# A change to a kernel

A Trainium2 kernel in Tile. Each change is traced through the code before it is run; then its result is given, and at the end why.

## The inputs

From the reference program:

~~~python
kernel_name = 'mk_xattn_ffn_d1_seqx_r2_db2d44'
~~~

The reference program's inputs, by name, type and shape:

~~~text
x: float32 [32, 512, 512]
ctx_1024: float32 [32, 512, 512]
L0_xattn_Wq: float32 [512, 512]
L0_xattn_bq: float32 [512]
L0_xattn_Wk: float32 [512, 512]
L0_xattn_bk: float32 [512]
L0_xattn_Wv: float32 [512, 512]
L0_xattn_bv: float32 [512]
L0_ffn_gate_weight: float32 [8, 512]
L0_ffn_ln_gamma: float32 [512]
L0_ffn_ln_beta: float32 [512]
L0_ffn_wi: float32 [8, 512, 2048]
L0_ffn_wo: float32 [8, 2048, 512]
L0_ffn_conf_w1: float32 [256, 512]
L0_ffn_conf_b1: float32 [256]
L0_ffn_conf_w2: float32 [1, 256]
L0_ffn_conf_b2: float32 [1]
L0_ffn_comp_w: float32 [1, 512]
L0_ffn_comp_b: float32 [1]
~~~

## The kernel

This version passes the check below. Parts that the changes do not touch are left out, as marked.

~~~python
import heapq
from contextlib import ExitStack
import numpy as np
import concourse.bass as bass
import concourse.tile as tile
from concourse import mybir
from concourse._compat import with_exitstack
from concourse.masks import make_identity
F32 = mybir.dt.float32
I32 = mybir.dt.int32
AF = mybir.ActivationFunctionType
ALU = mybir.AluOpType
AX = mybir.AxisListType
P = 128
B, S, D = 32, 512, 512
E, I = 8, 2048
CAP = 1024
TC = S // P
DC = D // P
IC = I // P
EPS = 1e-5
FILTER0 = float(np.exp(4.5j * np.arctan(np.log(1e-10))).real)
UNFILLED = float(1 << 20)
def _constants():
# ... lines 25 to 54 left out
    def parts(even, odd):
        even = even[0:P].reshape(P, 2, 2, P // 2).transpose(0, 2, 1, 3).reshape(P, 1, 2 * P)
        return np.concatenate([even, odd.reshape(2, P, 2 * P).transpose(1, 0, 2)], axis=1)
# ... lines 58 to 67 left out
    return {"fwd": f(fwd), "fwdq": f(fwdq), "inv": f(inv), "wave": f(wave)}, float(gain)
def _bc(ap, shape):
    return ap.to_broadcast(shape)
@with_exitstack
def tile_xattn_ffn(ctx: ExitStack, tc: tile.TileContext, a: dict, gain: float):
# ... lines 73 to 75 left out
    const = ctx.enter_context(tc.tile_pool(name="const", bufs=1))
    dram = ctx.enter_context(tc.tile_pool(name="dram", bufs=1, space=bass.MemoryType.DRAM))
    tokbuf = dram.tile([n_tok, D], F32, name="tokbuf")
    meta = [dram.tile([n_slot, 2], I32, name=f"meta{t}") for t in range(TC)]
    ident = const.tile([P, P], F32, name="ident")
    make_identity(nc, ident)
    gamma = const.tile([P, DC], F32, name="gamma")
    nc.sync.dma_start(gamma, a["gamma"])
    beta = const.tile([P, DC], F32, name="beta")
    nc.sync.dma_start(beta, a["beta"])
    marks = attention_and_routing(tc, a, gain, ident, gamma, beta, tokbuf, meta)
    experts(tc, a, ident, gamma, beta, tokbuf, meta, marks)
class Timeline:
    def __init__(self):
        self.heap, self.count = [], 0
    def at(self, t, f, *args):
        heapq.heappush(self.heap, (t, self.count, f, args))
        self.count += 1
    def steps(self, t, dt, gen):
        def step():
            for _ in gen:
                yield dt
        self.at(t, step)
    def run(self):
        while self.heap:
            t, _, f, args = heapq.heappop(self.heap)
            more = f if hasattr(f, "__next__") else f(*args)
            if f is not next and hasattr(more, "__next__"):
                wait = next(more, None)
                if wait is not None:
                    self.at(t + wait, more)
def in_order(tc, first):
    last = {}
    for ins in list(tc.nc.cur_bb.bb.instructions)[first:]:
        prev = last.get(ins.engine)
        if prev is not None:
            tc.add_manual_dep(
                ins, prev,
                mybir.DependencyInfo(mybir.DependencyClass.NoSync, mybir.DependencyReason.DATA),
                reason="planned order",
            )
        last[ins.engine] = ins.name
def rsqrt(nc, pool, x, n, name, most, tag):
    y = pool.tile([P, n], F32, tag=f"rs_y{tag}", bufs=1 + (tag == "n"), name=f"rs_{name}", padded_shape=[P, most])
    bits = pool.tile([P, n], I32, tag=f"rs_i{tag}", bufs=1 + (tag == "n"), name=f"rsi_{name}", padded_shape=[P, most])
    nc.vector.tensor_scalar(bits, x.bitcast(I32), 1, None, ALU.logical_shift_right)
    yield y
    nc.vector.tensor_scalar(y.bitcast(I32), bits, -1.0, float(0x5F3759DF), ALU.mult, ALU.add)
    yield y
    t = pool.tile([P, n], F32, tag=f"rs_t{tag}", bufs=1 + (tag == "n"), name=f"rst_{name}", padded_shape=[P, most])
    for _ in range(3):
        nc.vector.tensor_tensor(t, y, y, ALU.mult)
        yield y
        nc.vector.scalar_tensor_tensor(t, t, -0.5, x, ALU.mult, ALU.mult)
        yield y
        nc.vector.scalar_tensor_tensor(y, t, 1.5, y, ALU.add, ALU.mult)
        yield y
def exp(nc, pool, x, n, name, most):
    tile1 = lambda tag, dt: pool.tile([P, n], dt, tag=tag, name=f"{tag}_{name}", padded_shape=[P, most], bufs=1)
    ki, k, r, e, two = (
        tile1(t, d) for t, d in (("ex_i", I32), ("ex_k", F32), ("ex_r", F32), ("ex_e", F32), ("ex_2", I32))
    )
# ... lines 138 to 156 left out
def attention_and_routing(tc, a, gain, ident, gamma, beta, tokbuf, meta):
    nc = tc.nc
    x_in, ctx_in = a["x"], a["ctx"]
    H = TC // 2
    HS = S // 2
    L = P + 1
    Q = P // DC
    first = len(nc.cur_bb.bb.instructions)
    plan = Timeline()
    at, steps = plan.at, plan.steps
    ROW = 61.0
    base = [0.0] + [53.1 + ROW * b for b in range(B + 2)]
    end = base[B]
    marks = {}
    with ExitStack() as es:
        pool = lambda name, bufs, **kw: es.enter_context(tc.tile_pool(name=name, bufs=bufs, **kw))
# ... lines 173 to 179 left out
        prodp = pool("prodp", 1)
# ... lines 181 to 183 left out
        tokp = pool("tokp", 1)
        xzp = pool("xzp", 2)
        nyp = pool("nyp", 2)
        sm = pool("sm", 2)
# ... lines 188 to 192 left out
        tt = nc.vector.tensor_tensor
        tok_rows = lambda ap: ap.rearrange("(t p) d -> p t d", p=P)
        rows = lambda ap: ap.rearrange("(c p) n -> p c n", p=P)
        w = [{} for _ in range(B)]
        nmean, vsum, fac, off = (wp.tile([P, B, TC], F32, name=n) for n in ("nmean", "vsum", "fac", "off"))
        wave = wp.tile([P, TC], F32, name="wave")
        fwd = fwdp.tile([P, 1 + H, 2 * P], F32, name="fwd")
        fwdq = fwdp.tile([P, 1 + H, 2 * P], F32, name="fwdq")
        inv = wp.tile([P, 2, P + HS], F32, name="inv")
        wt = {n: wtp.tile([P, DC, D], F32, name=f"w{n}") for n in "kvq"}
        bias = dr.tile([3, 4, HS], F32, name="bias", bufs=1)
        plain = {}
        gate = wp.tile([P, DC, Q], F32, name="gate")
        four = wp.tile([P, E], F32, name="four")
        ones = wp.tile([P, P], F32, name="ones")
        tri = wp.tile([P, P], F32, name="tri")
        iota8 = wp.tile([P, TC, E], F32, name="iota8")
        iota8m = wp.tile([P, TC, E], F32, name="iota8m")
        itok = wp.tile([P, TC], F32, name="itok")
        empty = wp.tile([P, E * CAP // P, 2], I32, name="empty")
        before = [None] * (B + 1)
        def load_weight(n):
            p, tag = {"k": (resp, "r"), "v": (resp, "r"), "q": (tokp, "tok")}[n]
            plain[n] = p.tile([P, DC, D], F32, tag=tag, name=f"w{n}_plain")
            nc.sync.dma_start(plain[n], rows(a[f"w{n}"]))
        def turn_weight(n, h, copy):
            copy(
                wt[n][:, :, h * HS : (h + 1) * HS].rearrange("p c (f j) -> p c f j", j=2),
                plain[n].rearrange("p c (j h f) -> p c h f j", j=2, h=2)[:, :, h],
            )
        def offsets():
            plain = prodp.tile([1, 3, D], F32, tag="pb", name="bias_plain")
# ... lines 225 to 227 left out
            t = prodp.tile([1, 3, 4, HS], F32, tag="pa", name="bias_blocks")
# ... lines 229 to 237 left out
        def small_tables():
# ... lines 239 to 253 left out
            before[0] = sm.tile([P, TC + 1, E], F32, tag="before", name="before_0", bufs=2)
            nc.vector.memset(before[0][:, 0, :], 0.0)
        def load_stats(b):
            p, tag = (tokp, "tokT") if b == 1 else (xsp, "xs")
            w[b]["xs"] = p.tile([P, TC, D], F32, tag=tag, name=f"xs_{b}")
            nc.sync.dma_start(w[b]["xs"], tok_rows(x_in[b]))
        def stats(b, t0, t1):
            def sums(t):
                if t == 0:
                    w[b]["total"] = sm.tile([P, TC], F32, tag="total", name=f"total_{b}")
                x = w[b]["xs"][:, t, :]
                nc.scalar.activation(x, x, AF.Identity, accum_out=w[b]["total"][:, t : t + 1])
            def squares(t):
                x = w[b]["xs"][:, t, :]
                nc.scalar.activation(
                    x, x, AF.Square, bias=nmean[:, b, t : t + 1], accum_out=vsum[:, b, t : t + 1]
                )
# ... lines 271 to 274 left out
        def first_stats(t):
            if "mx" not in w[0]:
                w[0]["mx"] = sm.tile([P, TC, 2], F32, tag="mv", name="mx")
            mv = w[0]["mx"]
            st = sm.tile([P, 6], F32, tag="bnst", name=f"bx_{t}")
            nc.vector.bn_stats(st, w[0]["xs"][:, t, :])
            nc.vector.bn_aggr(mv[:, t, :], st)
            if t == TC - 1:
                nc.vector.tensor_scalar(nmean[:, 0, :], mv[:, :, 0], -1.0, None, ALU.mult)
                nc.vector.tensor_scalar(vsum[:, 0, :], mv[:, :, 1], float(D), None, ALU.mult)
        def factors(b0, b1):
            n = (b1 - b0) * TC
            most = 10 * TC
            flat = lambda ap: ap[:, b0:b1, :].rearrange("p b t -> p (b t)")
            tile1 = lambda tag: sm.tile([P, n], F32, tag=tag, name=f"{tag}_{b0}", padded_shape=[P, most], bufs=1)
            v, nm = flat(vsum), flat(nmean)
            arg = sm.tile([P, 2 * n], F32, tag="fa", name=f"fa_{b0}", padded_shape=[P, 2 * most], bufs=1)
            nc.vector.tensor_scalar(arg[:, 0:n], v, 1.0 / D, EPS, ALU.mult, ALU.add)
            yield
            nc.vector.tensor_scalar(arg[:, n:], v, 1e-30, None, ALU.add)
            yield
            for r in rsqrt(nc, sm, arg, 2 * n, f"f{b0}", 2 * most, "f"):
                yield
            rs, zr = r[:, 0:n], r[:, n : 2 * n]
            s0 = tile1("s")
            nc.vector.scalar_tensor_tensor(s0, v, -1.0, zr, ALU.mult, ALU.mult)
            yield
            tt(s0, s0, rs, ALU.mult)
            yield
            for s in exp(nc, sm, s0, n, f"{b0}", most):
                yield
            nc.vector.tensor_scalar(s, s, 1.0, None, ALU.add)
            yield
            nc.vector.reciprocal(s, s)
            yield
            u = tile1("u")
            for _ in range(10):
                nc.vector.tensor_scalar(u, s, -1.0, 1.0, ALU.mult, ALU.add)
                yield
                nc.vector.scalar_tensor_tensor(s, s, 3.9, u, ALU.mult, ALU.mult)
                yield
            nc.vector.tensor_scalar(s, s, -0.5, 0.1, ALU.add, ALU.mult)
            yield
            nc.vector.scalar_tensor_tensor(s, s, 1.0, rs, ALU.add, ALU.mult)
            yield
            shape = [P, b1 - b0, TC]
            tt(fac[:, b0:b1, :], s.rearrange("p (b t) -> p b t", t=TC), _bc(wave.unsqueeze(1), shape), ALU.mult)
            yield
            nc.gpsimd.tensor_tensor(flat(off), flat(fac), nm, ALU.mult)
            yield
        def load(b, n, src):
            w[b][n] = inp.tile([P, TC, D], F32, tag=n, name=f"{n}_{b}")
            nc.sync.dma_start(w[b][n], tok_rows(src[b]))
        def fold(b, n, tag, i, eng=nc.gpsimd):
            if i == 0:
                w[b][tag] = foldp.tile([P, 2, H, D], F32, tag=tag, name=f"{tag}_{b}")
            src, to = w[b][n], w[b][tag]
            out, l, r, op = (
                (to[:, 1], src[:, 0:H, :], src[:, H:TC, :], ALU.subtract),
                (src[:, 0:H, :], src[:, 0:H, :], src[:, H:TC, :], ALU.add),
                (to[:, 0, 0, :], src[:, 0, :], src[:, 1, :], ALU.add),
                (to[:, 0, 1, :], src[:, 0, :], src[:, 1, :], ALU.subtract),
            )[i]
            eng.tensor_tensor(out, l, r, op)
        def scale(b, t):
            x = w[b]["x"][:, t, :]
            nc.scalar.activation(
                x, x, AF.Identity, bias=off[:, b, t : t + 1], scale=fac[:, b, t : t + 1]
            )
        def forward(b, src, table, tag, t):
            def mm(dc):
                if dc == 0:
                    w[b][tag] = fp.tile([P, DC, S], F32, tag=tag, name=f"{tag}_{b}")
                w[b]["ps", tag, dc] = ps = ps_f.tile([P, S], F32, tag="psf", name=f"ps_{tag}_{b}_{dc}")
                even = ps[:, 0:HS].rearrange("p (r q f) -> p q r f", r=2, q=2)
                for i in range(H):
                    nc.tensor.matmul(
                        ps[:, HS:], w[b][src][:, 1, i, dc * P : (dc + 1) * P], table[:, 1 + i, :],
                        start=(i == 0), stop=(i == H - 1),
                    )
                for q in range(2):
                    nc.tensor.matmul(
                        even[:, q], w[b][src][:, 0, q, dc * P : (dc + 1) * P],
                        table[:, 0, q * P : (q + 1) * P].rearrange("p (r f) -> p r f", r=2),
                        start=True, stop=True,
                    )
            for dc in range(DC):
                at(t + 1.31 * dc, mm, dc)
                at(t + 1.31 * (dc + 1) + 0.05, lambda dc=dc: nc.scalar.copy(w[b][tag][:, dc, :], w[b]["ps", tag, dc]))
        def project(b, n, c, t0, t1, t_blk):
# ... lines 365 to 368 left out
            def mm(ri):
                if ri == 0:
                    w[b][key] = ps_p.tile([P, 2, D], F32, tag="psp", name=f"pp_{n}_{b}_{c}")
                for dc in range(DC):
                    lo = (c * 2 + ri) * P
                    nc.tensor.matmul(
                        w[b][key][:, ri, :], w[b][f][:, dc, lo : lo + P], wt[n][:, dc, :],
                        start=(dc == 0), stop=(dc == DC - 1),
                    )
            def nyquist():
                if "ny" not in w[b]:
                    w[b]["ny"] = nyp.tile([1, 3, D], F32, tag="ny", name=f"ny_{b}", bufs=1)
                nc.scalar.copy(w[b]["ny"][:, i, :], w[b][key][0:1, 1, :])
            def no_imaginary():
                row = w[b][key][0:1, 1, :]
                nc.scalar.activation(row, row, AF.Copy, scale=0.0)
            def halves():
                w[b]["xz", n, c] = xzp.tile([P, 2, HS], F32, tag="xz", name=f"xz_{n}_{b}_{c}")
                nc.scalar.copy(w[b]["xz", n, c][:, ::-1, :], w[b][key][:, :, HS:])
            def block(part, op):
                if ("blk", c) not in w[b]:
                    w[b]["blk", c] = blkp.tile(
                        [P, 3, 4, 2 * (P if c else L)], F32, tag=f"blk{c}", name=f"blk{c}_{b}"
                    )
                tt(blk()[:, part, 0 : 2 * P], w[b][key][:, :, 0:HS], w[b]["xz", n, c], op)
# ... lines 394 to 402 left out
        def nyquist_lanes(b, lo, hi, t, t_blk):
            n = hi - lo
            def out():
                w[b]["nyid", lo] = dr.tile([n, D], F32, tag=f"nyid{n}", name=f"nyid_{b}_{lo}")
                nc.sync.dma_start(
                    w[b]["nyid", lo].rearrange("n d -> (n d)").unsqueeze(0),
                    w[b]["ny"][:, lo:hi, :].rearrange("o n d -> o (n d)"),
                )
            def back():
                w[b]["nyi", lo] = nyp.tile([P, n, 2, 2], F32, tag="nyi", name=f"nyi_{b}_{lo}", padded_shape=[P, 3, 2, 2])
                with nc.allow_non_contiguous_dma(reason="one row"):
                    nc.sync.dma_start(
                        w[b]["nyi", lo], w[b]["nyid", lo].rearrange("n (h f j) -> f n h j", h=2, j=2)
                    )
            def offset():
                nc.gpsimd.dma_start(
                    w[b]["blk", 0][0:1, lo:hi, :, 0 : 2 * P], bias[lo:hi].unsqueeze(0), accum_op=ALU.add
                )
            def spread():
                lane = w[b]["nyi", lo]
                b5 = w[b]["blk", 0][:, lo:hi].rearrange("p n (r q) x -> p n r q x", r=2)[:, :, :, :, 2 * P :]
                nc.gpsimd.tensor_copy(b5[:, :, :, 0, :], lane)
                nc.gpsimd.tensor_copy(b5[:, :, 0, 1, :], lane[:, :, 0, :])
                nc.gpsimd.tensor_scalar(b5[:, :, 1, 1, :], lane[:, :, 1, :], -1.0, None, ALU.mult)
# ... lines 427 to 430 left out
        def matrix_product(b, c, second):
# ... lines 432 to 437 left out
            ab = [
                prodp.tile([P, 16 * L], F32, tag=tag, name=f"{tag}_{name}")[:, 0 : 16 * n].rearrange(
# ... lines 440 to 466 left out
            o = blkp.tile([P, 8 * L], F32, tag="prod", name=f"o_{name}", bufs=2)
# ... lines 468 to 474 left out
        def components(b, c):
            if c == 0:
                w[b]["y"] = yp.tile([P, 2, 2, D], F32, tag="y", name=f"y_{b}")
            o5 = w[b]["o", c].rearrange("p (r q) (f j) -> p r q j f", r=2, j=2)
            if c == 0:
                lane = w[b]["nyo"] = nyp.tile([P, 2, 2], F32, tag="nyo", name=f"nyo_{b}")
# ... lines 481 to 490 left out
        def nyquist_row(b, t):
            def out():
                w[b]["nyod"] = dr.tile([P, 4], F32, tag="nyod", name=f"nyod_{b}")
                nc.sync.dma_start(w[b]["nyod"], w[b]["nyo"].rearrange("p j h -> p (j h)"))
            def back():
                with nc.allow_non_contiguous_dma(reason="one row"):
                    marks["row"] = nc.sync.dma_start(
                        w[b]["y"][0:1, 0, 1, :].rearrange("o (g f) -> o g f", f=P),
                        w[b]["nyod"].rearrange("f (o g) -> o g f", o=1),
                    )
            at(t, out)
            at(t + 2.1, back)
        def inverse_even(b):
            for q in range(2):
                w[b]["ps", q] = ps_f.tile([P, D], F32, tag="psf", name=f"even_{b}_{q}")
            for ri in range(2):
                for q in range(2):
                    k = slice(q * P // 2, (q + 1) * P // 2)
                    nc.tensor.matmul(
                        w[b]["ps", q], inv[k, ri, 0:P], w[b]["y"][k, 0, ri, :], start=(ri == 0), stop=(ri == 1)
                    )
        def second(b):
            w[b]["r"] = resp.tile([P, TC, D], F32, tag="r", name=f"r_{b}")
            nc.scalar.copy(w[b]["r"][:, 1, :], w[b]["ps", 1])
        def even(b, t):
            r = w[b]["r"]
            tt(r[:, t, :], w[b]["ps", 0], r[:, 1, :], (ALU.add, ALU.subtract)[t])
        def inverse_odd(b, t):
            w[b]["ps", t] = ps = ps_f.tile([P, D], F32, tag="psf", name=f"odd_{b}_{t}")
            for ri in range(2):
                nc.tensor.matmul(
                    ps, inv[:, ri, (1 + t) * P : (2 + t) * P], w[b]["y"][:, 1, ri, :], start=(ri == 0), stop=(ri == 1)
                )
        def odd(b, t, h, last=False):
            r = w[b]["r"]
            part = r[:, (h if last else 0) * H + t, :]
            tt(r[:, h * H + t, :], part, w[b]["ps", t], (ALU.add, ALU.subtract)[h])
        def add_input(b):
            nc.gpsimd.dma_start(w[b]["r"], tok_rows(x_in[b]), accum_op=ALU.add)
        def residual(b, t_even, t_odd, t_input):
            at(t_even, inverse_even, b)
            at(t_even + 1.85, second, b)
            at(t_even + 2.55, even, b, 0)
            at(t_even + 3.15, even, b, 1)
            for t in range(H):
                at(t_odd + 1.75 * t, inverse_odd, b, t)
                at(t_odd + 1.75 * (t + 1) + 0.1, odd, b, t, 1)
                at(t_odd + 1.75 * (t + 1) + 0.7, odd, b, t, 0)
            at(t_input, add_input, b)
        def residual_last(b, t_even, t_odd):
            def copy(t):
                r = w[b]["r"]
                nc.scalar.copy(r[:, H + t, :], r[:, t, :])
            at(t_even, inverse_even, b)
            at(t_even + 1.85, second, b)
            for t in range(H):
                at(t_even + 2.55 + 0.6 * t, even, b, t)
                at(t_even + 3.2 + 0.7 * t, copy, t)
                at(t_odd + 1.75 * t, inverse_odd, b, t)
                s = t_odd + 1.75 * (t + 1) + 0.1
                at(s, odd, b, t, 0, True)
                at(s + 0.6, odd, b, t, 1, True)
                at(s + 1.2, bn, b, t)
                at(s + 1.9, bn, b, H + t)
            at(t_even + 4.7, add_input, b)
        def bn(b, t):
            if "mv" not in w[b]:
                w[b]["mv"] = sm.tile([P, TC, 2], F32, tag="mv", name=f"mv_{b}")
            st = sm.tile([P, 6], F32, tag="bnst", name=f"bn_{b}_{t}")
            nc.vector.bn_stats(st, w[b]["r"][:, t, :])
            nc.vector.bn_aggr(w[b]["mv"][:, t, :], st)
        def norms(b):
            mv = w[b]["mv"]
            arg = sm.tile([P, 2, TC], F32, tag="na", name=f"na_{b}")
            nc.vector.tensor_scalar(arg[:, 0, :], mv[:, :, 1], EPS, None, ALU.add)
            yield
            nc.vector.scalar_tensor_tensor(arg[:, 1, :], arg[:, 0, :], EPS, mv[:, :, 1], ALU.mult, ALU.add)
            yield
            for r in rsqrt(nc, sm, arg.rearrange("p a t -> p (a t)"), 2 * TC, f"n{b}", 2 * TC, "n"):
                yield
            r = r.rearrange("p (a t) -> p a t", a=2)
            w[b]["rs"] = r[:, 1, :]
            w[b]["nm"] = nm = sm.tile([P, 2, TC], F32, tag="nb", name=f"nb_{b}")
            marks["norms"] = nc.vector.scalar_tensor_tensor(
                nm, r, -1.0, _bc(mv[:, :, 0].unsqueeze(1), [P, 2, TC]), ALU.mult, ALU.mult
            )
            yield
            w[b]["one"] = one = sm.tile([P, TC], F32, tag="n1", name=f"n1_{b}")
            nc.gpsimd.tensor_scalar(one, r[:, 0, :], 1.0, None, ALU.add)
            yield
        def token(b, t):
            if t == 0:
                w[b]["tok"] = tokp.tile([P, TC, D], F32, tag="tok", name=f"tok_{b}")
            nc.scalar.activation(
                w[b]["tok"][:, t, :], w[b]["r"][:, t, :], AF.Identity,
                bias=w[b]["nm"][:, 1, t : t + 1], scale=w[b]["rs"][:, t : t + 1],
            )
        def result(b, t):
            r = w[b]["r"][:, t, :]
            nc.scalar.activation(
                r, r, AF.Identity, bias=w[b]["nm"][:, 0, t : t + 1], scale=w[b]["one"][:, t : t + 1]
            )
        def store(b, to, n):
            marks[n, b] = nc.sync.dma_start(tok_rows(to[b * S : (b + 1) * S, :]), w[b][n])
        def transposes(b, dc, ts, psum=None):
            if "tokT" not in w[b]:
                w[b]["tokT"] = tokp.tile([P, DC, S], F32, tag="tokT", name=f"tokT_{b}")
            if ("pt", dc) not in w[b]:
                w[b]["pt", dc] = psum() if psum else ps_t.tile([P, S], F32, tag="pst", name=f"pt_{b}_{dc}")
            for t in ts:
                nc.tensor.transpose(
                    w[b]["pt", dc][:, t * P : (t + 1) * P], w[b]["tok"][:, t, dc * P : (dc + 1) * P], ident
                )
        def turned(b, dc, vector=False):
            to, ps = w[b]["tokT"][:, dc, :], w[b]["pt", dc]
            g, o = gamma[:, dc : dc + 1], beta[:, dc : dc + 1]
            if vector:
                nc.vector.tensor_scalar(to, ps, g, o, ALU.mult, ALU.add)
            else:
                nc.scalar.activation(to, ps, AF.Identity, bias=o, scale=g)
        def logits(b):
            w[b]["lp"] = ps_t.tile([P, S], F32, tag="pst", name=f"lp_{b}")
            for dc in range(DC):
                nc.tensor.matmul(
                    w[b]["lp"][dc * Q : (dc + 1) * Q, :], gate[:, dc, :], w[b]["tokT"][:, dc, :],
                    start=True, stop=True,
                )
        def shares(b):
            w[b]["lps"] = w[b]["tokT"][:, 0, :]
            nc.scalar.copy(w[b]["lps"], w[b]["lp"])
        def add_shares(b):
            w[b]["lg"] = ps_s.tile([P, TC, E], F32, tag="pss", name=f"lg_{b}")
            for t in range(TC):
                nc.tensor.matmul(
                    w[b]["lg"][:, t, :], w[b]["lps"][:, t * P : (t + 1) * P], four, start=True, stop=True
                )
        def choose(b):
            shape = [P, TC, E]
            tile8 = lambda n: sm.tile(shape, F32, tag=n, name=f"{n}_{b}")
            tile1 = lambda n: sm.tile([P, TC], F32, tag=n, name=f"{n}_{b}")
            bc = lambda ap: _bc(ap.unsqueeze(2), shape)
            lg = w[b]["lg"]
            mx = tile1("mx")
            nc.vector.tensor_reduce(mx, lg, AX.X, ALU.max)
            yield
            d = tile8("d")
            tt(d, lg, bc(mx), ALU.subtract)
            ex = tile8("ex")
            nc.scalar.activation(ex, d, AF.Exp)
            d8 = tile8("d8")
            yield
            nc.vector.tensor_scalar(d8, d, 0.0, float(-E), ALU.is_ge, ALU.mult)
            yield
            tt(d8, d8, iota8, ALU.add)
            yield
            w[b]["top"] = top = tile1("top")
            nc.vector.tensor_reduce(top, d8, AX.X, ALU.min)
            yield
            w[b]["hot"] = hot = tile8("hot")
            tt(hot, iota8m, bc(top), ALU.is_equal)
            yield
            for t in range(TC):
                tt(before[b][:, t + 1, :], before[b][:, t, :], hot[:, t, :], ALU.add)
                yield
            w[b]["row"] = row = sm.tile([P, TC, 2], I32, tag="row", name=f"row_{b}")
            nc.vector.tensor_scalar(row[:, :, 0], itok, float(b * S), None, ALU.add)
            yield
            den = tile1("den")
            nc.vector.tensor_reduce(den, ex, AX.X, ALU.add)
            yield
            nc.vector.reciprocal(row.bitcast(F32)[:, :, 1], den)
            yield
            nc.vector.tensor_scalar(top, top, float(E), float(CAP), ALU.add, ALU.mult)
            yield
        def ranks(b):
            w[b]["rk"] = rk = ps_s.tile([P, TC, E], F32, tag="pss", name=f"rk_{b}")
            flat = lambda ap: ap.rearrange("p t e -> p (t e)")
            nc.tensor.matmul(flat(rk), tri, flat(w[b]["hot"]), start=True, stop=False)
            nc.tensor.matmul(flat(rk), ones, flat(before[b][:, 0:TC, :]), start=False, stop=True)
        def place(b):
            hot, top = w[b]["hot"], w[b]["top"]
            tt(hot, w[b]["rk"], hot, ALU.mult)
            yield
            rank = sm.tile([P, TC], F32, tag="rank", name=f"rank_{b}")
            nc.vector.tensor_reduce(rank, hot, AX.X, ALU.add)
            yield
            tt(top, top, rank, ALU.add)
            yield
            nc.vector.tensor_scalar(rank, rank, float(CAP), UNFILLED, ALU.is_ge, ALU.mult)
            yield
            w[b]["slot"] = slot = sm.tile([P, TC], I32, tag="slot", name=f"slot_{b}")
            marks["slot"] = tt(slot, top, rank, ALU.add)
            yield
        def count(b):
            if b + 1 < B:
                before[b + 1] = sm.tile([P, TC + 1, E], F32, tag="before", name=f"before_{b + 1}", bufs=2)
                nc.vector.tensor_copy(before[b + 1][:, 0, :], before[b][:, TC, :])
        def scatter(b):
            for t in range(TC):
                nc.gpsimd.indirect_dma_start(
                    out=meta[t],
                    out_offset=bass.IndirectOffsetOnAxis(ap=w[b]["slot"][:, t : t + 1], axis=0),
                    in_=w[b]["row"][:, t, :],
                    in_offset=None,
                    bounds_check=E * CAP - 1,
                    oob_is_err=False,
                )
        pair = {}
        def two(dc):
            if dc % 2 == 0:
                pair[dc // 2] = ps_p.tile([P, 2, S], F32, tag="psp", name=f"pt_pair_{dc // 2}")
            return pair[dc // 2][:, dc % 2, :]
# ... lines 703 to 731 left out
        for b in range(2, B):
            ahead += [(b, 19.4, 36.6)] + [(b, 47.0, 55.0)] * (b < 11)
        for b, (row, t0, t1) in zip(range(2, B), ahead):
            stats(b, base[row] + t0, base[row] + t1)
            if b + 1 < B:
                at(base[row] + t1 + 3.0, load_stats, b + 1)
        steps(14.5, 0.21, factors(0, 2))
        steps(51.2, 0.5, factors(2, 4))
        for b0, b1 in ((4, 7), (7, 13), (13, 23), (23, B)):
            two_rows = b0 > 7
            chain = factors(b0, b1)
            for r in range(b0 - 2 - two_rows, b0 - 1):
                for i in range(30 if two_rows else 60):
                    at(base[r] + 36.0 + (1.1 if two_rows else 0.55) * i, next, chain, None)
        for b in range(B):
            o = base[b]
            last = b == B - 1
            if b == 0:
                for i in range(4):
                    at((-3.6, -2.5, -1.4, -0.8)[i], fold, 0, "ctx", "cs", i, nc.vector)
                    at((29.6, 30.7, 31.8, 32.4)[i], fold, 0, "x", "qs", i, nc.vector)
                for t in range(TC):
                    at(26.6 + 0.74 * t, scale, 0, t)
            if b + 1 < B:
                tx, tc_, tq, tq2 = {0: (40.2, 35.0, 43.5, 45.7), 1: (35.2, 29.0, 38.3, 43.9)}.get(
                    b, (10.7, 11.0, 19.5, 31.0)
                )
                for t in range(TC):
                    at(o + tx + 0.74 * t, scale, b + 1, t)
                for i in range(4):
                    at(o + tc_ + (0.0, 2.8, 5.6, 7.0)[i], fold, b + 1, "ctx", "cs", i)
                    at(
                        o + (tq, tq + 2.8, tq2, tq2 + 1.4)[i] - (0.0, 1.7, 0.0, 0.8)[i] * (b == 0),
                        fold, b + 1, "x", "qs", i, (nc.gpsimd, nc.vector)[b == 0],
                    )
                if b + 2 < B:
                    at(o + tc_ + 8.5, load, b + 2, "ctx", ctx_in)
                    at(o + tq2 + 2.9, load, b + 2, "x", x_in)
            forward(b, "cs", fwd, "cf", o)
            if b == 0:
                times = {"k0": (5.9, 9.35, 14.6), "v0": (12.8, 16.25, 21.5), "k1": (19.7, 23.15, 27.4)}
                times |= {"v1": (26.6, 30.05, 34.3), "q0": (39.3, 42.75, 48.0), "q1": (46.2, 49.65, 53.9)}
                forward(0, "qs", fwdq, "qf", 33.5)
            else:
                times = {"k0": (10.5, 13.95, 19.2), "q0": (17.4, 21.8, 27.0), "v0": (25.65, 29.55, 34.8)}
                times |= {"k1": (36.2, 43.9, 47.6), "q1": (47.3, 50.65, 54.8), "v1": (54.15, 57.6, 68.2)}
                if last:
                    times |= {"v1": (54.15, 59.4, 64.4)}
                forward(b, "qs", fwdq, "qf", o + 5.25)
# ... lines 781 to 793 left out
            nyquist_row(b, o + pt[2] + 0.7)
            steps(o + pt[3], 1.05, matrix_product(b, 1, False))
            steps(o + pt[4], 1.05, matrix_product(b, 1, True))
            steps(o + pt[5], 0.6, components(b, 1))
            o1, o2 = base[b + 1], base[b + 2]
            if not last:
                residual(b, o1 + 33.5, o1 + 40.4, o1 + 46.0)
            if b < B - 2:
                for t in range(TC):
                    at(o1 + 59.8 + 0.7 * t, bn, b, t)
                    at(o2 + 13.7 + 0.74 * t, token, b, t)
                    at(o2 + 50.4 + 0.74 * t, result, b, t)
                steps(o2 + 2.3, 0.5, norms(b))
                at(o2 + 16.8, store, b, tokbuf, "tok")
                at(o2 + 53.5, store, b, a["out"], "r")
                for dc, (t0, t1) in enumerate(((21.3, 21.8), (25.2, 26.9), (29.1, 29.6), (33.0, 33.9))):
                    at(o2 + t0, transposes, b, dc, range(TC))
                    at(o2 + t1, turned, b, dc)
                at(o2 + 35.2, logits, b)
                at(o2 + 36.3, shares, b)
                at(o2 + 39.65, add_shares, b)
                steps(o2 + 44.5, 0.4, choose(b))
                at(o2 + 51.5, count, b)
                at(o2 + 54.1, ranks, b)
                steps(o2 + 55.2, 0.35, place(b))
                at(o2 + 57.2, scatter, b)
            elif b == B - 2:
                for t in range(TC):
                    at(end + 14.9 + 0.7 * t, bn, b, t)
                    at(end + 20.8 + 0.72 * t, token, b, t)
                    at(end + 35.0 + 0.72 * t, result, b, t)
                steps(end + 17.7, 0.18, norms(b))
                at(end + 23.7, store, b, tokbuf, "tok")
                at(end + 38.0, store, b, a["out"], "r")
                for dc in range(DC):
                    other = lambda dc=dc: ps_p.tile([P, 2, S], F32, tag="psp", name=f"pt_{B - 2}_{dc}")[:, 0, :]
                    at(end + 23.7 + 0.9 * dc, transposes, b, dc, range(TC), other if dc % 2 else None)
                    at(end + 24.3 + 0.9 * dc, turned, b, dc)
                at(end + 27.6, logits, b)
                at(end + 28.0, shares, b)
                at(end + 28.6, add_shares, b)
                steps(end + 29.2, 0.17, choose(b))
                at(end + 31.2, ranks, b)
                at(end + 32.2, count, b)
                steps(end + 32.3, 0.2, place(b))
                at(end + 33.4, scatter, b)
            else:
                residual_last(b, o + 57.6, end + 15.0)
                steps(end + 21.6, 0.25, norms(b))
                for t in range(TC):
                    at(end + 25.5 + 0.72 * t, token, b, t)
                    at(end + 38.5 + 0.72 * t, result, b, t)
                    for dc in range(DC):
                        at(end + 28.8 + 0.72 * t, transposes, b, dc, (t,), lambda dc=dc: two(dc))
                at(end + 28.4, store, b, tokbuf, "tok")
                at(end + 41.4, store, b, a["out"], "r")
                for dc in range(DC):
                    at(end + 31.8 + 0.7 * (dc // 2), turned, b, dc, dc % 2 == 1)
                at(end + 33.3, logits, b)
                at(end + 34.4, shares, b)
                at(end + 35.1, add_shares, b)
                steps(end + 35.5, 0.22, choose(b))
                at(end + 37.9, ranks, b)
                steps(end + 38.9, 0.22, place(b))
                at(end + 40.1, scatter, b)
        plan.run()
        in_order(tc, first)
        return marks
P1, P2, P3, P4, P5, P6, P7 = (0, 0), (1, 2), (6, 3), (3, 6), (4, 4), (5, 5), (2, 1)
def sums_a(nc, s):
    tt = nc.vector.tensor_tensor
    tt(s(4), s(2), s(3), ALU.add)
    tt(s(5), s(4), s(0), ALU.subtract)
    tt(s(6), s(1), s(5), ALU.subtract)
    return tt(s(2), s(0), s(2), ALU.subtract)
def sums_b(nc, s):
    tt = nc.vector.tensor_tensor
    tt(s(4), s(1), s(0), ALU.subtract)
    tt(s(5), s(3), s(4), ALU.subtract)
    tt(s(6), s(2), s(5), ALU.subtract)
    tt(s(1), s(3), s(1), ALU.subtract)
def block_product(nc, psum, temp, name, lhs, rhs, k, out=(None,) * 4, then=(None,) * 4):
    tt = nc.vector.tensor_tensor
    def product(n, which):
        to = psum.tile([P, 2, 256], F32, tag="r", name=f"r{n}_{name}")
        a, b = which
        for m in range(2):
            for i in range(k):
                nc.tensor.matmul(to[:, m, :], lhs(a, m, i), rhs(b, i), start=(i == 0), stop=(i == k - 1))
        return to
    tile = lambda tag, **kw: temp.tile([P, 2, 256], F32, tag=tag, name=f"{tag}_{name}", **kw)
    c = list(out)
    def result(i, place, x, y):
        c[i] = place if c[i] is None else c[i]
        tt(c[i], x, y, ALU.add)
        if then[i] is not None:
            then[i]()
# ... lines 891 to 902 left out
def experts(tc, a, ident, gamma, beta, tokbuf, meta, marks):
    nc = tc.nc
    after = lambda i: tc.issue_after(getattr(i, "ins", i))
    n_tok = B * S
    SC = CAP // P
    H = min(512, CAP)
    HC = H // P
    G = 4
    N = 256
    with ExitStack() as es:
        pool = lambda name, bufs, **kw: es.enter_context(tc.tile_pool(name=name, bufs=bufs, **kw))
        wip = pool("wip", 1)
# ... lines 915 to 922 left out
        def load_wi(e, g):
            t = wip.tile([P, 7, 2, N], F32, tag=f"wi{g}", name=f"wi_{e}_{g}")
            for h in range(2):
                cut = a["wi"][e][:, (h * G + g) * N : (h * G + g + 1) * N]
                nc.sync.dma_start(
                    t[:, 2 * h : 2 * h + 2].rearrange("p s k i -> p (s k) i"),
                    cut.rearrange("(c p) i -> p c i", p=P),
                )
            return t
        def sum_wi(t):
            sums_a(nc, lambda s: t[:, s])
            return t
        def load_wo(e):
            t = [wop.tile([P, 2 * G, N], F32, tag=f"wo{s}", name=f"wo_{e}_{s}") for s in range(7)]
            for s in range(4):
                i, d = divmod(s, 2)
                cut = a["wo"][e][i * I // 2 : (i + 1) * I // 2, d * N : (d + 1) * N]
                nc.sync.dma_start(t[s], cut.rearrange("(k p) d -> p k d", p=P))
            return t
        def sum_wo(t):
            for h in range(2):
                sums_b(nc, lambda s: t[s][:, h * G : (h + 1) * G])
            return t
# ... lines 946 to 950 left out
        ms = gp.tile([P, TC, E * SC, 2], I32, tag="g", name="ms")
# ... lines 952 to 956 left out
        both = gp.tile([P, 2, E * SC, 2], I32, tag="g", name="both")
        tid = mp.tile([P, E, SC], I32, name="tid")
        wgt = mp.tile([P, E, SC], F32, name="wgt")
        for to, src, mid, op in (
            (tid, ms[:, :, :, 0], both[:, :, :, 0], ALU.min),
            (wgt, ms.bitcast(F32)[:, :, :, 1], both.bitcast(F32)[:, :, :, 1], ALU.max),
        ):
            nc.vector.tensor_tensor(mid, src[:, 0:2], src[:, 2:4], op)
            nc.vector.tensor_tensor(to.rearrange("p e c -> p (e c)"), mid[:, 0], mid[:, 1], op)
        gid = mp.tile([P, E, SC], I32, name="gid")
        nc.vector.tensor_scalar(gid, tid, float(n_tok - 1), None, ALU.min)
        def gather(e, half):
            toks = []
            for c in range(half * HC, (half + 1) * HC):
                t = gp.tile([P, D], F32, tag="g", name=f"g_{e}_{c}")
# ... lines 972 to 981 left out
        def turn(e, half, toks):
            t = tp.tile([P, 7, 2, N], F32, tag="xt", name=f"xt_{e}_{half}")
            for dc in range(DC):
                pt = ps_x.tile([P, H], F32, tag="psx", name=f"ept_{e}_{half}_{dc}")
# ... lines 986 to 996 left out
        def finish(e, half, c):
            for s in range(HC):
                h, m = divmod(s, 2)
                col = half * HC + s
                o = gp.tile([P, D], F32, tag="g", name=f"o_{e}_{col}")
# ... lines 1002 to 1017 left out
        for e in range(E):
            for half in range(CAP // H):
# ... lines 1020 to 1022 left out
                for g in range(G):
                    h = hp.tile([P, 7, 2, N], F32, tag=f"h{g}", name=f"h_{e}_{half}_{g}")
# ... lines 1025 to 1048 left out
def _build(inputs):
    import concourse.bacc as bacc
    table, gain = _constants()
    g = lambda name: np.ascontiguousarray(inputs[name])
    t = lambda name: np.ascontiguousarray(np.asarray(inputs[name]).T)
    arrays = {
        "x": g("x"),
        "ctx": g("ctx_1024"),
        "wq": t("L0_xattn_Wq"),
        "wk": t("L0_xattn_Wk"),
        "wv": t("L0_xattn_Wv"),
        "bq": g("L0_xattn_bq").reshape(1, D),
        "bk": g("L0_xattn_bk").reshape(1, D),
        "bv": g("L0_xattn_bv").reshape(1, D),
        "gate": t("L0_ffn_gate_weight"),
        "gamma": np.ascontiguousarray(g("L0_ffn_ln_gamma").reshape(DC, P).T),
        "beta": np.ascontiguousarray(g("L0_ffn_ln_beta").reshape(DC, P).T),
        "wi": g("L0_ffn_wi"),
        "wo": g("L0_ffn_wo"),
        **table,
    }
    nc = bacc.Bacc("TRN2", target_bir_lowering=False, num_devices=1)
    args = {
        n: nc.dram_tensor(f"in_{n}", v.shape, mybir.dt.from_np(v.dtype), kind="ExternalInput").ap()
        for n, v in arrays.items()
    }
    args["out"] = nc.dram_tensor("out_0", (B * S, D), F32, kind="ExternalOutput").ap()
    with tile.TileContext(nc) as tc:
        tile_xattn_ffn(tc, args, gain)
    return nc, {f"in_{n}": v for n, v in arrays.items()}
def kernel(**inputs):
    from concourse.bass_utils import run_bass_kernel_spmd as run
    nc, arrays = _build(inputs)
    r = run(nc, [arrays], core_ids=[0])
    return r.results[0]["out_0"].reshape(B, S, D)
~~~

## The check

Each version is built for the chip and then run in the instruction-level simulator with its race detector on. The run must end, and the outputs must be finite and agree with the reference within bounds. A version can fail by a data race, a semaphore race, a deadlock, NaN or inf, wrong values, a read of memory that it has not written, or a refusal by the build. The simulator fills memory that was never written with NaN and refuses most reads of bytes that still belong to an earlier tile. Tile gives a tile its slot at its first write; tiles of one tag take their slots in the order in which the code first writes them, while other ready work may be reordered; a deadlock over slots is found when the kernel is built.

## Change 1, to the kernel above

~~~diff
--- before.py
+++ after.py
@@ -320,22 +320,26 @@
             shape = [P, b1 - b0, TC]
             tt(fac[:, b0:b1, :], s.rearrange("p (b t) -> p b t", t=TC), _bc(wave.unsqueeze(1), shape), ALU.mult)
             yield
-            nc.gpsimd.tensor_tensor(flat(off), flat(fac), nm, ALU.mult)
+            tt(flat(off), flat(fac), nm, ALU.mult)
             yield
         def load(b, n, src):
             w[b][n] = inp.tile([P, TC, D], F32, tag=n, name=f"{n}_{b}")
             nc.sync.dma_start(w[b][n], tok_rows(src[b]))
-        def fold(b, n, tag, i, eng=nc.gpsimd):
+        def fold(b, n, tag, i):
             if i == 0:
                 w[b][tag] = foldp.tile([P, 2, H, D], F32, tag=tag, name=f"{tag}_{b}")
             src, to = w[b][n], w[b][tag]
-            out, l, r, op = (
-                (to[:, 1], src[:, 0:H, :], src[:, H:TC, :], ALU.subtract),
-                (src[:, 0:H, :], src[:, 0:H, :], src[:, H:TC, :], ALU.add),
-                (to[:, 0, 0, :], src[:, 0, :], src[:, 1, :], ALU.add),
-                (to[:, 0, 1, :], src[:, 0, :], src[:, 1, :], ALU.subtract),
-            )[i]
-            eng.tensor_tensor(out, l, r, op)
+            if i == 0:
+                tt(to[:, 1], src[:, 0:H, :], src[:, H:TC, :], ALU.subtract)
+            else:
+                tt(to[:, 0, i - 1, :], src[:, 0, :], src[:, 1, :], (ALU.add, ALU.subtract)[i - 1])
+        def fold_sum(b, n):
+            src = w[b][n]
+            upper = src[:, H:TC, :] if n == "x" else tok_rows(ctx_in[b])[:, H:TC, :]
+            nc.gpsimd.dma_start(src[:, 0:H, :], upper, accum_op=ALU.add)
+        def fold_sum_now(b, n):
+            src = w[b][n]
+            tt(src[:, 0:H, :], src[:, 0:H, :], src[:, H:TC, :], ALU.add)
         def scale(b, t):
             x = w[b]["x"][:, t, :]
             nc.scalar.activation(
@@ -522,9 +526,34 @@
                     ps, inv[:, ri, (1 + t) * P : (2 + t) * P], w[b]["y"][:, 1, ri, :], start=(ri == 0), stop=(ri == 1)
                 )
         def odd(b, t, h, last=False):
+            if "sum" not in w[b]:
+                w[b]["sum"] = sm.tile([P, TC], F32, tag="sum", name=f"sum_{b}")
             r = w[b]["r"]
             part = r[:, (h if last else 0) * H + t, :]
-            tt(r[:, h * H + t, :], part, w[b]["ps", t], (ALU.add, ALU.subtract)[h])
+            to = h * H + t
+            nc.vector.scalar_tensor_tensor(
+                r[:, to, :], part, 1.0, w[b]["ps", t], ALU.mult, (ALU.add, ALU.subtract)[h],
+                accum_out=w[b]["sum"][:, to : to + 1],
+            )
+        def means(b, last=False):
+            w[b]["ng"] = sm.tile([P, TC], F32, tag="ng", name=f"ng_{b}")
+            if last:
+                nc.vector.tensor_scalar(w[b]["ng"], w[b]["sum"], -1.0 / D, None, ALU.mult)
+            else:
+                nc.vector.scalar_tensor_tensor(
+                    w[b]["ng"], w[b]["sum"], -1.0 / D, nmean[:, b, :], ALU.mult, ALU.add
+                )
+        def square(b, t):
+            if "sq" not in w[b]:
+                w[b]["sq"] = sm.tile([P, TC], F32, tag="sq", name=f"sq_{b}")
+            if t == 0 and b < B - 1:
+                w[b]["tok"] = tokp.tile([P, TC, D], F32, tag="tok", name=f"tok_{b}")
+            elif t == 0:
+                w[b]["room"] = prodp.tile([P, TC, D], F32, tag="pa", name="room")
+            nc.scalar.activation(
+                w[b]["tok" if b < B - 1 else "room"][:, t, :], w[b]["r"][:, t, :], AF.Square,
+                bias=w[b]["ng"][:, t : t + 1], accum_out=w[b]["sq"][:, t : t + 1],
+            )
         def add_input(b):
             nc.gpsimd.dma_start(w[b]["r"], tok_rows(x_in[b]), accum_op=ALU.add)
         def residual(b, t_even, t_odd, t_input):
@@ -536,6 +565,7 @@
                 at(t_odd + 1.75 * t, inverse_odd, b, t)
                 at(t_odd + 1.75 * (t + 1) + 0.1, odd, b, t, 1)
                 at(t_odd + 1.75 * (t + 1) + 0.7, odd, b, t, 0)
+            at(t_input, means, b)
             at(t_input, add_input, b)
         def residual_last(b, t_even, t_odd):
             def copy(t):
@@ -550,36 +580,26 @@
                 s = t_odd + 1.75 * (t + 1) + 0.1
                 at(s, odd, b, t, 0, True)
                 at(s + 0.6, odd, b, t, 1, True)
-                at(s + 1.2, bn, b, t)
-                at(s + 1.9, bn, b, H + t)
             at(t_even + 4.7, add_input, b)
-        def bn(b, t):
-            if "mv" not in w[b]:
-                w[b]["mv"] = sm.tile([P, TC, 2], F32, tag="mv", name=f"mv_{b}")
-            st = sm.tile([P, 6], F32, tag="bnst", name=f"bn_{b}_{t}")
-            nc.vector.bn_stats(st, w[b]["r"][:, t, :])
-            nc.vector.bn_aggr(w[b]["mv"][:, t, :], st)
+            at(t_odd + 5.0, means, b, True)
         def norms(b):
-            mv = w[b]["mv"]
             arg = sm.tile([P, 2, TC], F32, tag="na", name=f"na_{b}")
-            nc.vector.tensor_scalar(arg[:, 0, :], mv[:, :, 1], EPS, None, ALU.add)
-            yield
-            nc.vector.scalar_tensor_tensor(arg[:, 1, :], arg[:, 0, :], EPS, mv[:, :, 1], ALU.mult, ALU.add)
+            nc.vector.tensor_scalar(arg[:, 0, :], w[b]["sq"], 1.0 / D, EPS, ALU.mult, ALU.add)
+            yield
+            nc.vector.tensor_scalar(arg[:, 1, :], w[b]["sq"], (1.0 + EPS) / D, EPS * EPS, ALU.mult, ALU.add)
             yield
             for r in rsqrt(nc, sm, arg.rearrange("p a t -> p (a t)"), 2 * TC, f"n{b}", 2 * TC, "n"):
                 yield
             r = r.rearrange("p (a t) -> p a t", a=2)
             w[b]["rs"] = r[:, 1, :]
             w[b]["nm"] = nm = sm.tile([P, 2, TC], F32, tag="nb", name=f"nb_{b}")
-            marks["norms"] = nc.vector.scalar_tensor_tensor(
-                nm, r, -1.0, _bc(mv[:, :, 0].unsqueeze(1), [P, 2, TC]), ALU.mult, ALU.mult
-            )
+            marks["norms"] = tt(nm, r, _bc(w[b]["ng"].unsqueeze(1), [P, 2, TC]), ALU.mult)
             yield
             w[b]["one"] = one = sm.tile([P, TC], F32, tag="n1", name=f"n1_{b}")
-            nc.gpsimd.tensor_scalar(one, r[:, 0, :], 1.0, None, ALU.add)
+            nc.vector.tensor_scalar(one, r[:, 0, :], 1.0, None, ALU.add)
             yield
         def token(b, t):
-            if t == 0:
+            if "tok" not in w[b]:
                 w[b]["tok"] = tokp.tile([P, TC, D], F32, tag="tok", name=f"tok_{b}")
             nc.scalar.activation(
                 w[b]["tok"][:, t, :], w[b]["r"][:, t, :], AF.Identity,
@@ -737,36 +757,34 @@
                 at(base[row] + t1 + 3.0, load_stats, b + 1)
         steps(14.5, 0.21, factors(0, 2))
         steps(51.2, 0.5, factors(2, 4))
-        for b0, b1 in ((4, 7), (7, 13), (13, 23), (23, B)):
-            two_rows = b0 > 7
-            chain = factors(b0, b1)
-            for r in range(b0 - 2 - two_rows, b0 - 1):
-                for i in range(30 if two_rows else 60):
-                    at(base[r] + 36.0 + (1.1 if two_rows else 0.55) * i, next, chain, None)
+        steps(base[2] + 3.0, 1.1, factors(4, 7))
+        steps(base[5] + 3.0, 1.1, factors(7, 13))
+        steps(base[10] + 5.0, 1.9, factors(13, 23))
+        steps(base[20] + 5.0, 1.9, factors(23, B))
         for b in range(B):
             o = base[b]
             last = b == B - 1
             if b == 0:
-                for i in range(4):
-                    at((-3.6, -2.5, -1.4, -0.8)[i], fold, 0, "ctx", "cs", i, nc.vector)
-                    at((29.6, 30.7, 31.8, 32.4)[i], fold, 0, "x", "qs", i, nc.vector)
+                for n, tag, t0 in (("ctx", "cs", -3.6), ("x", "qs", 29.6)):
+                    at(t0, fold, 0, n, tag, 0)
+                    at(t0 + 1.1, fold_sum_now, 0, n)
+                    at(t0 + 2.2, fold, 0, n, tag, 1)
+                    at(t0 + 2.8, fold, 0, n, tag, 2)
                 for t in range(TC):
                     at(26.6 + 0.74 * t, scale, 0, t)
             if b + 1 < B:
-                tx, tc_, tq, tq2 = {0: (40.2, 35.0, 43.5, 45.7), 1: (35.2, 29.0, 38.3, 43.9)}.get(
-                    b, (10.7, 11.0, 19.5, 31.0)
+                tx, tc0, tc1, tx0, tx1 = {0: (40.2, 34.0, 47.5, 43.5, 45.7), 1: (35.2, 29.0, 43.0, 39.0, 52.0)}.get(
+                    b, (10.7, 8.0, 24.2, 14.2, 28.2)
                 )
                 for t in range(TC):
                     at(o + tx + 0.74 * t, scale, b + 1, t)
-                for i in range(4):
-                    at(o + tc_ + (0.0, 2.8, 5.6, 7.0)[i], fold, b + 1, "ctx", "cs", i)
-                    at(
-                        o + (tq, tq + 2.8, tq2, tq2 + 1.4)[i] - (0.0, 1.7, 0.0, 0.8)[i] * (b == 0),
-                        fold, b + 1, "x", "qs", i, (nc.gpsimd, nc.vector)[b == 0],
-                    )
-                if b + 2 < B:
-                    at(o + tc_ + 8.5, load, b + 2, "ctx", ctx_in)
-                    at(o + tq2 + 2.9, load, b + 2, "x", x_in)
+                for n, tag, t0, t1, src in (("ctx", "cs", tc0, tc1, ctx_in), ("x", "qs", tx0, tx1, x_in)):
+                    at(o + t0, fold, b + 1, n, tag, 0)
+                    at(o + t0 + 1.1, fold_sum_now if (b, n) == (0, "x") else fold_sum, b + 1, n)
+                    at(o + t1, fold, b + 1, n, tag, 1)
+                    at(o + t1 + 0.6, fold, b + 1, n, tag, 2)
+                    if b + 2 < B:
+                        at(o + t1 + 1.2, load, b + 2, n, src)
             forward(b, "cs", fwd, "cf", o)
             if b == 0:
                 times = {"k0": (5.9, 9.35, 14.6), "v0": (12.8, 16.25, 21.5), "k1": (19.7, 23.15, 27.4)}
@@ -800,10 +818,10 @@
                 residual(b, o1 + 33.5, o1 + 40.4, o1 + 46.0)
             if b < B - 2:
                 for t in range(TC):
-                    at(o1 + 59.8 + 0.7 * t, bn, b, t)
+                    at(o2 + 1.0 + 1.31 * t, square, b, t)
                     at(o2 + 13.7 + 0.74 * t, token, b, t)
                     at(o2 + 50.4 + 0.74 * t, result, b, t)
-                steps(o2 + 2.3, 0.5, norms(b))
+                steps(o2 + 6.0, 0.45, norms(b))
                 at(o2 + 16.8, store, b, tokbuf, "tok")
                 at(o2 + 53.5, store, b, a["out"], "r")
                 for dc, (t0, t1) in enumerate(((21.3, 21.8), (25.2, 26.9), (29.1, 29.6), (33.0, 33.9))):
@@ -819,10 +837,10 @@
                 at(o2 + 57.2, scatter, b)
             elif b == B - 2:
                 for t in range(TC):
-                    at(end + 14.9 + 0.7 * t, bn, b, t)
+                    at(end + 3.0 + 0.9 * t, square, b, t)
                     at(end + 20.8 + 0.72 * t, token, b, t)
                     at(end + 35.0 + 0.72 * t, result, b, t)
-                steps(end + 17.7, 0.18, norms(b))
+                steps(end + 15.0, 0.2, norms(b))
                 at(end + 23.7, store, b, tokbuf, "tok")
                 at(end + 38.0, store, b, a["out"], "r")
                 for dc in range(DC):
@@ -839,23 +857,25 @@
                 at(end + 33.4, scatter, b)
             else:
                 residual_last(b, o + 57.6, end + 15.0)
-                steps(end + 21.6, 0.25, norms(b))
                 for t in range(TC):
-                    at(end + 25.5 + 0.72 * t, token, b, t)
+                    at(end + 20.1 + 0.72 * t, square, b, t)
+                steps(end + 22.9, 0.19, norms(b))
+                for t in range(TC):
+                    at(end + 26.0 + 0.72 * t, token, b, t)
                     at(end + 38.5 + 0.72 * t, result, b, t)
                     for dc in range(DC):
-                        at(end + 28.8 + 0.72 * t, transposes, b, dc, (t,), lambda dc=dc: two(dc))
-                at(end + 28.4, store, b, tokbuf, "tok")
+                        at(end + 29.3 + 0.72 * t, transposes, b, dc, (t,), lambda dc=dc: two(dc))
+                at(end + 28.9, store, b, tokbuf, "tok")
                 at(end + 41.4, store, b, a["out"], "r")
                 for dc in range(DC):
-                    at(end + 31.8 + 0.7 * (dc // 2), turned, b, dc, dc % 2 == 1)
-                at(end + 33.3, logits, b)
-                at(end + 34.4, shares, b)
-                at(end + 35.1, add_shares, b)
-                steps(end + 35.5, 0.22, choose(b))
-                at(end + 37.9, ranks, b)
-                steps(end + 38.9, 0.22, place(b))
-                at(end + 40.1, scatter, b)
+                    at(end + 32.3 + 0.7 * (dc // 2), turned, b, dc, dc % 2 == 1)
+                at(end + 33.8, logits, b)
+                at(end + 34.9, shares, b)
+                at(end + 35.6, add_shares, b)
+                steps(end + 36.0, 0.22, choose(b))
+                at(end + 38.4, ranks, b)
+                steps(end + 39.4, 0.22, place(b))
+                at(end + 40.6, scatter, b)
         plan.run()
         in_order(tc, first)
         return marks
~~~

### Trace

1. Hunks in order.
 - `factors`: the last product into `off` moves from Pool to DVE.
 - `fold` loses `eng` and its in-place sum. `fold_sum` is a Pool DMA with `accum_op=ALU.add` into `src[:, 0:H, :]`; `fold_sum_now` is the same sum on DVE.
 - `odd` becomes `scalar_tensor_tensor` with `accum_out` into a new tag "sum". `means` writes "ng"; `square` writes "sq" plus scratch in `tok` (b<31) or `room` (prodp tag "pa").
 - `residual` and `residual_last` get `means`; `bn` goes.
 - `norms` reads `sq` and `ng`; `one` moves to DVE; `token` creates its tile only if absent.
 - Schedule: starts of `factors`, fold times, square and norms times, and the tail shifted by about 0.5.

2. `fold` and the sums. Old index 0 wrote `to[:, 1]` as a difference, 1 summed in place, 2 and 3 wrote `to[:, 0, 0]` and `to[:, 0, 1]`. New i=0 is the difference, i=1 gives index 0 with add, i=2 gives index 1 with subtract. Calls come at t0, t0+1.1, t1, t1+0.6. In middle rows ctx runs at 8.0, 9.1, 24.2, 24.8 and x at 14.2, 15.3, 28.2, 28.8. The difference reads the lower half before the sum overwrites it, so values match.

3. Is the DRAM source of the ctx sum the same data as `src[:, H:TC, :]`? `load` fills ctx with `tok_rows(src[b])`, and `tok_rows(ctx_in[b])[:, H:TC, :]` has that layout. Only x goes through `scale`, and for x the source is the scaled SBUF half. The scales finish at 10.7+2.22=12.92, before 14.2; in row 0 at 42.42 before 43.5; in row 1 at 37.42 before 39.0. Source and destination halves are disjoint, shape [P,2,512], partitions in dim 0.

4. Legality and order of that DMA. The Trainium skill ties accumulating DMAs to the GpSimd queue, which is the one used. It also warns that an accumulate loses a write that lands in between. The neighbours on these bytes are the tile's own `load` (a writer, earlier), fold 0 (a reader, earlier), for x the scales (writers, earlier) and folds 1 and 2 (readers, later). All are accesses of one tile, so Tile inserts the semaphore waits, and no other DMA targets those bytes until `load` of b+2 at t1+1.2, into a later tile after the last fold.

5. Slots of cs and qs, with the worst assumption of one buffer. `cs_{b+1}` is first written at o+8.0; the last reader of `cs_b` is forward dc=3 at o+3.93. `qs_{b+1}` is written at o+14.2; the last forward on `qs_b` is at o+5.25+3.93=9.18. In row 0, qs forward ends at 37.43 and `qs_1` starts at 43.5. Row 1 starts cs at 29.0 and qs at 39.0. Row 1's x finishes at 52.6, before row 2. No first write precedes a needed reader in plan order.

6. `factors` start times: could one read `vsum` before `stats` wrote it? `stats` and the first `ahead` entries are left out. The old code still bounds them. The first instruction of old factors(7,13), at base[4]+36.0, read rows 7 to 12, while row 4's first visible entry has its squares only from 36.6. With k hidden entries, row 3's second entry is stats of 5+k, so k must be at least 7, covering batches 2 to 8 ahead of the visible row 2 entries. New factors(4,7) at base[2]+3.0 needs only 4 to 6. Provided the hidden entries lie in rows 0 and 1, they are ready; their times are not printed.

7. The other starts. (7,13) at base[5]+3 needs 12, and row 4's second entry already gives 7+k≥14. (13,23) at base[10]+5 needs 22; row 9 gives 17+k≥24. (23,32) at base[20]+5 needs 31; row 19 gives 28+k≥35, beyond the end. All are met.

8. Do the chains end before `scale`? The old plan gave each at most 60 pulls and had to finish the chain. 60 steps of 1.1 from base[2]+3 end by base[3]+8, against the first scale at base[3]+10.7. (7,13) has the same margin at base[6]. At 1.9, the third ends by base[11]+58, needed at base[12]+10.7; the fourth likewise. Successive chains do not overlap in their one-buffer tags.

9. `odd`: `scalar_tensor_tensor(r, part, 1.0, ps, mult, add/subtract)` gives part ± ps, the old value. There is one PSUM tensor input, with fp32 out to SBUF; the accumulator column is `to`, and (t,h) covers 0..3 exactly once. "sum" is created at the first call. Would the accumulator be a sum even where op1 is subtract? The Trainium skill does not say for this opcode; summing is the ordinary meaning of `accum_out`, as in the ScalarE uses here. This remains unproved by the page.

10. `means`. For b<31 the sums precede `add_input`, so they cover attention only; adding `nmean[:, b, :]` (minus the mean of x, as `first_stats` shows for batch 0) gives minus the full mean. For b=31 `add_input` is at t_even+4.7 and the odd products at end+16.85 to 19.2, so the sums include x and `last=True` omits nmean. `means` at end+20.0 follows the last odd at 19.2.

11. `square` and `norms`. r is complete at o1+46 plus the DMA, and squares run at o2+1.0 to 4.93. `sq` is Σ(r−mean)². arg0 = sq/D+EPS; arg1 = var(1+EPS)+EPS², equal to the old (var+EPS)·EPS+var. nm = r·ng, the old r·(−mean). Norms has 2+11+1+1=15 instructions: from o2+6.0 at 0.45 it ends at 12.3 before token 13.7; from end+15 at 0.2 at 17.8 before 20.8; from end+22.9 at 0.19 at 25.56 before 26.0. For batch 31 the squares end at 22.26, before 22.9. Names `rs`, `nm` and `one` exist when read.

12. `tok` slots (one buffer). `tok_b` is now first written at o2+1.0; readers of `tok_{b-1}` end with transposes at o1+33.0, 29 earlier. Batch 30 writes at end+3.0. Tight place: `tok_31` is first written at end+26.0, yet transposes(30, dc=3) is at end+26.4. Does ACT wait on PE in a cycle? That transpose takes psp, needing at most turned dc=1 at 25.2, which precedes the token on ACT; dc=2 at 25.5 takes pst, needing turned dc=0 at 24.3. PE can proceed, so the wait ends.

13. `room`: 4·512=2048 floats in tag "pa", whose existing tile has 16·129=2064, so the slot does not grow. Its earlier users are batch 31's matrix products, which feed `y`, and thus precede inverse_odd and the square. It is written and never read, so stale bytes do not matter. Could an expert load over prodp's area, issued on SP early, close a cycle? Those lines are left out. Square 31 depends on r and `ng`, hence ACT, DVE, PE and the Pool input DMA; no printed SP load after `marks["row"]` feeds it.

14. Tail shifts: token ends at 28.16, store at 28.9, transposes from 29.3 to 31.46, turned from 32.3, logits 33.8, choose from 36.0. Each chain keeps its former order. "sum", "ng" and "sq" add 16 payload bytes per buffer per partition; growth is tiny and the total cannot be formed.

15. Forecast. No fault is found on the printed lines. The riskiest new access is the accumulating DMA `nc.gpsimd.dma_start(src[:, 0:H, :], upper, accum_op=ALU.add)`, closed by `fold` 0 and `scale` preceding it on the same tile and by Tile's waits. Residual doubts are the hidden `ahead` entries and the meaning of `accum_out`. A pass is expected.

Verdict before the run: it passes the check (chance of passing: 79 in 100).

### Result

The version passed the check. It also gave the right result on a Trainium2 chip.

## Why change 1 passed

A near version deadlocked:

~~~text
DeadlockException: Deadlock detected!
Tile wi_1_0_13724 (needed by I-13725, InstDMACopy from kernel.py::944) is waiting for a slot of tag 'wi0' of pool 'wip' (bufs=1); all of that tag's slots are held by wi_0_0_12978.
Tile wi_1_1_13731 (needed by I-13732, InstDMACopy from kernel.py::944) is waiting for a slot of tag 'wi1' of pool 'wip' (bufs=1); all of that tag's slots are held by wi_0_1_12981.
Tile wi_1_2_13738 (needed by I-13739, InstDMACopy from kernel.py::944) is waiting for a slot of tag 'wi2' of pool 'wip' (bufs=1); all of that tag's slots are held by wi_0_2_12984.
[cut]
~~~

From that version to this one:

~~~diff
--- before.py
+++ after.py
@@ -547,8 +547,11 @@
             if "sq" not in w[b]:
                 w[b]["sq"] = sm.tile([P, TC], F32, tag="sq", name=f"sq_{b}")
-            if t == 0:
-                w[b]["junk"] = tokp.tile([P, TC, D], F32, tag="tok", name=f"junk_{b}")
+            if t == 0 and b < B - 1:
+                w[b]["tok"] = tokp.tile([P, TC, D], F32, tag="tok", name=f"tok_{b}")
+            elif t == 0:
+                w[b]["room"] = prodp.tile([P, TC, D], F32, tag="pa", name="room")
             nc.scalar.activation(
-                w[b]["junk"][:, t, :], w[b]["r"][:, t, :], AF.Square, bias=w[b]["ng"][:, t : t + 1], accum_out=w[b]["sq"][:, t : t + 1]
+                w[b]["tok" if b < B - 1 else "room"][:, t, :], w[b]["r"][:, t, :], AF.Square,
+                bias=w[b]["ng"][:, t : t + 1], accum_out=w[b]["sq"][:, t : t + 1],
             )
         def add_input(b):
@@ -597,5 +600,5 @@
             yield
         def token(b, t):
-            if t == 0:
+            if "tok" not in w[b]:
                 w[b]["tok"] = tokp.tile([P, TC, D], F32, tag="tok", name=f"tok_{b}")
             nc.scalar.activation(
@@ -856,22 +859,22 @@
                 residual_last(b, o + 57.6, end + 15.0)
                 for t in range(TC):
-                    at(end + 20.1 + 0.7 * t, square, b, t)
-                steps(end + 21.6, 0.25, norms(b))
+                    at(end + 20.1 + 0.72 * t, square, b, t)
+                steps(end + 22.9, 0.19, norms(b))
                 for t in range(TC):
-                    at(end + 25.5 + 0.72 * t, token, b, t)
+                    at(end + 26.0 + 0.72 * t, token, b, t)
                     at(end + 38.5 + 0.72 * t, result, b, t)
                     for dc in range(DC):
-                        at(end + 28.8 + 0.72 * t, transposes, b, dc, (t,), lambda dc=dc: two(dc))
-                at(end + 28.4, store, b, tokbuf, "tok")
+                        at(end + 29.3 + 0.72 * t, transposes, b, dc, (t,), lambda dc=dc: two(dc))
+                at(end + 28.9, store, b, tokbuf, "tok")
                 at(end + 41.4, store, b, a["out"], "r")
                 for dc in range(DC):
-                    at(end + 31.8 + 0.7 * (dc // 2), turned, b, dc, dc % 2 == 1)
-                at(end + 33.3, logits, b)
-                at(end + 34.4, shares, b)
-                at(end + 35.1, add_shares, b)
-                steps(end + 35.5, 0.22, choose(b))
-                at(end + 37.9, ranks, b)
-                steps(end + 38.9, 0.22, place(b))
-                at(end + 40.1, scatter, b)
+                    at(end + 32.3 + 0.7 * (dc // 2), turned, b, dc, dc % 2 == 1)
+                at(end + 33.8, logits, b)
+                at(end + 34.9, shares, b)
+                at(end + 35.6, add_shares, b)
+                steps(end + 36.0, 0.22, choose(b))
+                at(end + 38.4, ranks, b)
+                steps(end + 39.4, 0.22, place(b))
+                at(end + 40.6, scatter, b)
         plan.run()
         in_order(tc, first)
~~~

The easiest place to break is tag "tok" (`tokp = pool("tokp", 1)`) at the end. `square` for batch 31 runs from `end + 20.1`, interleaved with batch 30's `token` calls at `end + 20.8 + 0.72 * t`.

In the near version `junk_31` came from that tag. It was first written at end+20.1, ahead of `tok_30` at end+20.8, and stayed live until its last square at end+22.2. `in_order` chains each ACT instruction to the one before it. So the first token of batch 30 waits for the slot, while squares t=2 (21.5) and t=3 (22.2), needed to free it, stand behind that token on ACT. That cycle follows from the code. The message's visible lines name only `wi0` to `wi2`, whose expert tiles come later, so they are likely downstream of it.

This version puts batch 31's scratch in `w[b]["room"] = prodp.tile(...)`. For b<31 the scratch is `tok_b` itself, kept by `if "tok" not in w[b]`, so `tok_30` holds its slot from end+3.0. `tok_31` is first written at end+26.0; it waits for batch 30's last transpose (26.4), which needs no later ACT work: `turned` dc=1, which frees the "psp" slot for that transpose even if there is only one, is at 25.2.

The near version's `norms` also began at end+21.6, before its last square. Now it begins at 22.9, after 22.26.

The trace in hindsight. Step 12 comes closest to deciding it: it tests `tok_31` against batch 30's transposes. No step sees that squares of 31 interleave with tokens of 30, the reason for `room`.

Step 6 is false: "at base[4]+36.0". For b0=7 the range is 5 to 5, so base[5]+36.0. Row 4's second entry then counts, and "k must be at least 7" becomes at least 5, so the hidden entries surely cover only batches 2 to 6, not "2 to 8"; that is still enough for factors(4,7). The ready batches in step 7 become 12, 22 and 33; its starts still hold.

Step 13 is incomplete in "existing tile has 16·129=2064": `bias_blocks` in tag "pa" has 3·4·256=3072.

Steps 6, 7 and 13 rest partly on left-out lines. The pass settles the doubts on `accum_out` and the hidden `ahead` entries for this kernel.

To carry over. When scratch joins a one-buffer tag in a plan that pins each engine's order, check that no other tile of the tag is first written on that engine between the scratch's first and last use, the final batches' different timing included.
